# A change to a kernel

A Trainium2 kernel in raw Bass. Each change is traced through the code before it is run; then its result is given, and at the end why.

## The inputs

From the reference program:

~~~python
kernel_name = 'mk_vit_tower_cls_d1_tok_img768_r4_fd944c'
~~~

The reference program's inputs, by name, type and shape:

~~~text
x: float32 [16, 3, 96, 96]
cls_tok: float32 [1, 1, 192]
L0_tok_W: float32 [192, 3, 16, 16]
L0_tok_b: float32 [192]
L0_attn_W_q: float32 [192, 192]
L0_attn_W_k: float32 [192, 192]
L0_attn_W_v: float32 [192, 192]
L0_attn_W_o: float32 [192, 192]
L0_ffn_Wg: float32 [192, 8]
L0_ffn_bg: float32 [8]
L0_ffn_W1: float32 [8, 192, 768]
L0_ffn_b1: float32 [8, 768]
L0_ffn_W2: float32 [8, 768, 192]
L0_ffn_b2: float32 [8, 192]
~~~

## The kernel

This version passes the check below. Parts that the changes do not touch are left out, as marked.

~~~python
import concourse.bass as bass
from concourse import mybir
from contextlib import ExitStack, nullcontext
F32 = mybir.dt.float32
BF16 = mybir.dt.bfloat16
FP16 = mybir.dt.float16
F32R = mybir.dt.float32r
I32 = mybir.dt.int32
U32 = mybir.dt.uint32
ALU = mybir.AluOpType
ACT = mybir.ActivationFunctionType
AX = mybir.AxisListType
IMAGES = 16
SEQ = 37
GROUP = 3
TOK = GROUP * SEQ
N = IMAGES * SEQ
TILES = -(-N // TOK)
ROWS = [min(TOK, N - t * TOK) for t in range(TILES)]
D = 192
DA, DB = 128, D - 128
# ... lines 22 to 28 left out
E = 8
# ... lines 30 to 32 left out
BLK = 128
CAP = -(-N // BLK) * BLK
MAXB = CAP // BLK
SPARE = E * CAP
NB = (2 * N - E) // BLK + E
MINB = -(-2 * N // BLK)
C_TOK, C_GATE, C_IDX, C_X = 0, 1, 3, 3 + E
PAY = C_X + D
XIN = PAY + DB
# ... lines 42 to 48 stand in the diff
FH = F // 2
NB2 = NB + NB % 2
T_EXP, T_ROW, T_TURN, T_LIVE, T_END, T_COLS = 0, NB, 2 * NB, 3 * NB, 3 * NB + 1, 3 * NB + 3
FIRST_PARTS = {"ident": ((128, 128), F32), "image": ((TOK, GROUP), F32)}
REST_PARTS = {
    "ident_half": ((128, 128), BF16), "mask": ((TOK, SEQ + 1), BF16), "head_mask": ((HALF, LH), F32),
    "quad_mask": ((HALF, 2), F32), "pick": ((TOK, SEQ), F32), "w_o": ((HALF, 2, D), F32),
    "w_g": ((HALF + 1, 2, E), F32), "iota": ((1, E), BF16), "before": ((TOK, TOK + 1), BF16),
# ... lines 57 to 65 left out
def words(parts):
    return sum(part_words(shape, dt) for shape, dt in parts.values())
# ... lines 68 to 78 left out
def vit_block(nc, patches, w_tok, tok_rows, w_qkv, rope, packed_first, packed_rest, w1_a, w1_bb, w1_b, b1, w2,
              pad_rows, out):
    xs = nc.dram_tensor("dispatched", (SPARE + BLK, PAY), F32, kind="Internal").ap()
    ctx = ExitStack()
    with ctx:
        def sem(name):
            return ctx.enter_context(nc.semaphore(name))
        bank = [ctx.enter_context(nc.psum_tensor(f"bank{i}", [128, 512], F32)) for i in range(8)]
# ... lines 87 to 89 left out
        keep = Region(nc, start, top)
        first_pack = keep("first_pack", [128, words(FIRST_PARTS)])
        rest_pack = keep("rest_pack", [128, words(REST_PARTS)])
# ... lines 93 to 110 left out
        b1lo_sb = keep("b1lo_sb", [E, F], F32R)
        h = keep("h", [TOK, TILES, D])
        stats = keep("stats", [TOK, TILES, 6])
        mv = keep("mv", [TOK, TILES, 2])
        veps = keep("veps", [TOK, TILES])
        rstd = keep("rstd", [TOK, TILES])
        nhalf = keep("nhalf", [128, 1])
        preload = keep("preload", [128, 1])
        spent_at = keep.at
        aot = keep("aot", [HALF, 2, 2, TOK])
        hn2t = keep("hn2t", [HALF + 1, 2, 2, TOK])
        after_spent = keep.at
        warm = hn2t[0:HALF, 1, 1, 0:64].bitcast(BF16)
        smax = keep("smax", [TOK, UNITS])
        rsum = keep("rsum", [TOK, UNITS])
        pay_at = keep.at
        pay = keep("pay", [TOK, TILES, PAY])
# ... lines 128 to 141 stand in the diff
        table = keep("table", [128, NB])
        tablei = keep("tablei", [128, T_COLS], I32)
        spent = Region(nc, spent_at, after_spent)
        taken = spent("taken", [128, 3, BLK], F32R)
        y = spent("y", [BLK, 2, D])
        b1hi_sb = Region(nc, spent_at, after_spent)("b1hi_sb", [E, F], F32R)
        w_at = keep.at
        we = Region(nc, w_at, top)("we", [128, E, WCOLS], F32R)
# ... lines 150 to 155 left out
        xb2 = moe("xb2", [DB + 2, BLK], F32R)
# ... lines 157 to 172 left out
        early = Region(nc, w_at + EARLY * WCOLS * 4, top)
# ... lines 174 to 204 left out
        hn_ready = sem("hn_ready")
# ... lines 206 to 222 left out
        am_ready = sem("am_ready")
        aot_done = sem("aot_done")
        aot_copied = sem("aot_copied")
        wo_done = sem("wo_done")
        h2_ready = sem("h2_ready")
        lg_done = sem("lg_done")
        gneg_ready = sem("gneg_ready")
        gexp_ready = sem("gexp_ready")
# ... lines 231 to 233 left out
        row_ready = sem("row_ready")
# ... lines 235 to 248 left out
        lo_dve = sem("lo_dve")
        lo_pool = sem("lo_pool")
        early_free = sem("early_free")
# ... lines 252 to 274 left out
        def _(sp):
# ... lines 276 to 285 left out
            def load_raw(e):
                sp.dma_start(raw[e][:, A_LO:A_LO + F], w1_a[:, e, :]).then_inc(w_raw[e], 16)
                sp.dma_start(raw[e][0:DB, B_LO:B_LO + F], w1_b[:, e, :]).then_inc(w_raw[e], 16)
# ... lines 289 to 291 left out
            for e in range(EARLY - 1):
                load_raw(e)
            for s in range(2):
                rows = xs.rearrange("(a p) c -> p a c", p=BLK)[:, s::2, :]
                sp.dma_start(rows, pad_rows[:, s:s + 1, :].to_broadcast([BLK, rows.shape[1], PAY])).then_inc(padded, 16)
            load_raw(EARLY - 1)
            def store_h(t):
                n = ROWS[t]
                sp.wait_ge(h2_ready, t + 1)
# ... lines 301 to 303 left out
            sp.wait_ge(early_free, 1)
            for e in range(EARLY, E):
# ... lines 306 to 308 left out
            def load_block(b):
                row = sp.value_load(tablei[0:1, T_ROW + b:T_ROW + b + 1], min_val=0, max_val=SPARE)
# ... lines 311 to 313 left out
                sp.dma_start(xin[:, b % 2, 0:PAY], xs[bass.ds(row, BLK), :]).then_inc(xin_ld[b % 2], 16)
                sp.dma_start(xin[:, b % 2, PAY:XIN], xs[bass.ds(row, BLK), C_X + DA:PAY]).then_inc(xin_ld[b % 2], 16)
# ... lines 316 to 324 left out
        def _(pool):
            def root(t, rnd):
                n = ROWS[t]
                pool.wait_ge(veps_ready, rnd * TILES + t + 1)
                nc.gpsimd.tensor_tensor(rstd[0:n, t:t + 1], veps[0:n, t:t + 1], nhalf[0:n, :], ALU.pow)\
                    .then_inc(rstd_ready, 1)
            def split_w2(e):
                pool.wait_ge(w2_hi, e + 1)
                hl = we[:, e, W2_HL:WCOLS].rearrange("p (f c) -> p f c", c=2 * D)
                whole = raw[e][:, W2_HL:WCOLS].rearrange("p (f c) -> p f c", c=2 * D)
                nc.gpsimd.tensor_tensor(hl[:, :, D:2 * D], whole[:, :, D:2 * D], hl[:, :, 0:D], ALU.subtract)\
                    .then_inc(lo_pool, 1)
            def split_w1(e):
                pool.wait_ge(w1_hi, e + 1)
                nc.gpsimd.tensor_tensor(we[:, e, A_LO:A_LO + F], raw[e][:, A_LO:A_LO + F], we[:, e, A_HI:A_HI + F],
                                        ALU.subtract)
                nc.gpsimd.tensor_tensor(we[0:DB, e, B_LO:B_LO + F], raw[e][0:DB, B_LO:B_LO + F],
                                        we[0:DB, e, B_HI:B_HI + F], ALU.subtract).then_inc(lo_pool, 1)
            def bias_rows(e0, e1):
                if e1 > EARLY:
# ... lines 345 to 356 stand in the diff
            for t in range(TILES):
                root(t, 0)
            for s in range(2):
                pool.dma_start(out[N + s * BLK:N + s * BLK + BLK, :], pad_rows[:, s, C_X:PAY]).then_inc(added[s], 16)
            pool.wait_ge(ld_const, 16)
            nc.gpsimd.tensor_copy(vp[:, :, :, :, LD].rearrange("p t q i -> p (t q) i"),
                                  image_sb[:, :].unsqueeze(1).to_broadcast([TOK, TILES * QUADS, GROUP]))\
                .then_inc(ones_ready, 1)
            for t in range(TILES):
                n = ROWS[t]
                pool.wait_ge(rope_ready, t + 1)
                nc.gpsimd.tensor_tensor(qk[0:n, t, :], ropec[0:n, t % 2, :], ropes[0:n, t % 2, :], ALU.add)\
                    .then_inc(qk_ready, 1)
            pool.wait_ge(b1_hi, 1)
# ... lines 371 to 393 stand in the diff
            ends_at = [pool.value_load(tablei[0:1, T_END + s:T_END + s + 1], min_val=16 * (MINB // 2),
                                       max_val=8 * NB2 + 16) for s in range(2)]
            for b in range(NB):
                with used(b):
                    if b >= 1:
                        turn = pool.value_load(tablei[0:1, T_TURN + b:T_TURN + b + 1], min_val=16, max_val=8 * NB2 + 16)
                    pool.wait_ge(y_ready, b + 1)
# ... lines 401 to 403 left out
                    pool.indirect_dma_start(out, bass.IndirectOffsetOnAxis(ap=tokblk[:, b:b + 1], axis=0),
                                            y[:, b % 2, :], None, compute_op=ALU.add).then_inc(added[b % 2], 16)
# ... lines 406 to 408 left out
        def _(pe):
# ... lines 410 to 412 left out
            for _ in range(WARM):
                mm(bank[6][:, 0:4 * 128], warm[:, :], warm[:, :].unsqueeze(1).to_broadcast([HALF, 4, 128]), start=True,
                   stop=True)
            pe.wait_ge(ld_w, 16)
            for t in range(TILES):
                n = ROWS[t]
# ... lines 419 to 423 left out
            def normal_t(t):
                n = ROWS[t]
# ... lines 426 to 432 left out
            def project(t):
                n, b = ROWS[t], t % 2
# ... lines 435 to 447 left out
            def fill(bk, times):
                for _ in range(times):
                    mm(bank[bk][:, 0:4 * 128], identh_sb[0:TOK, :],
                       onesh_sb[:, :].unsqueeze(1).to_broadcast([TOK, 4, 128]), start=True, stop=True)
# ... lines 452 to 457 left out
            def qk_t(t):
                n = ROWS[t]
# ... lines 460 to 465 left out
                if t >= 5:
                    pe.wait_ge(row_ready, t - 4)
# ... lines 468 to 472 left out
            def scores(t):
                ni = ROWS[t] // SEQ
                s = bank[0][0:TOK, 0:4 * TOK]
                if t >= 1:
                    pe.wait_ge(less_ready, t)
                whole = s.rearrange("p (u k) -> p u k", k=SEQ) if ni == GROUP else \
                    s.rearrange("p (q c) -> p q c", c=TOK)[:, :, 0:SEQ]
                mm(whole, identh_sb[0:TOK, 0:TOK], mask_sb[:, 0:SEQ].unsqueeze(1).to_broadcast([TOK, QUADS * ni, SEQ]),
                   start=True, stop=False)
                pe.wait_ge(qs_ready, t + 1)
                pe.wait_ge(ks_ready, t + 1)
                for f in range(2):
                    o = s[:, f * 2 * TOK:(f + 1) * 2 * TOK].rearrange("p (q c) -> p q c", c=TOK)
                    for i in range(ni):
                        c = slice(SEQ * i, SEQ * i + SEQ)
                        last = mm(o[:, :, c], qs[:, f, i, :, :].rearrange("p l k -> p (l k)"), ks[:, :, f, c], start=False,
                                  stop=(f == 1 and i == ni - 1))
                last.then_inc(s_done, 1)
            def probs_t(t):
                n = ROWS[t]
                if t >= 1:
                    pe.wait_ge(pt_copied, t)
                else:
                    pe.wait_ge(v_ready, TILES - 1)
                fill(2, 4 if t == 0 else FILL_PROBS)
                pe.wait_ge(p_ready, t + 1)
                for q in range(QUADS):
                    last = tr(bank[2][0:n, TOK * q:TOK * q + TOK], probs[:, q, 0:n], ident_sb[0:TOK, 0:TOK])
                last.then_inc(pt_done, 1)
            def values(t):
                n = ROWS[t]
                ni = n // SEQ
                if t == 0:
                    pe.wait_ge(ones_ready, 1)
                    pe.wait_ge(v_ready, TILES)
                    pe.wait_ge(hnt_copied, TILES)
                else:
                    pe.wait_ge(am_ready, 2 * t)
                fill(3, FILL_VALUES)
                pe.wait_ge(pt_copied, t + 1)
                for q in range(QUADS):
                    o = bank[3 + q // 2][0:TOK, 0:2 * GROUP * PC].rearrange("p (i g c) -> p i g c", g=2, c=PC)
                    last = mm(o[:, 0:ni, q % 2, :], pt[0:n, q, :], vp[0:n, t, q, 0:ni, :], start=True, stop=True)
                    if q % 2 == 1:
# ... lines 517 to 527 stand in the diff
                        c = f * TOK + SEQ * i
                        last = mm(bank[7][0:HALF, c:c + SEQ], am[:, f, i, :, :].rearrange("p g d -> p (g d)"), pick_sb[:, :],
                                  start=True, stop=True)
                last.then_inc(aot_done, 1)
            def out_project(t):
# ... lines 533 to 538 stand in the diff
                last.then_inc(wo_done, 1)
            def gates_t(t):
                n = ROWS[t]
                pe.wait_ge(hn_ready, TILES + t + 1)
                if t >= 1:
                    pe.wait_ge(chosen_ready, t)
                tr(bank[5][0:HALF, 0:n], pay[0:n, t, C_X:C_X + HALF], ident_sb[0:n, 0:n])
                tr(bank[5][0:HALF, TOK:TOK + n], pay[0:n, t, C_X + HALF:PAY], ident_sb[0:n, 0:n])\
                    .then_inc(hnt_done, 1)
            def logits(t):
                n, b = ROWS[t], t % 2
                pe.wait_ge(hnt_copied, TILES + t + 1)
                if t == 0:
                    pe.wait_ge(ones_row, 1)
                    mm(bank[5][0:TOK, IO:IO + E], onesh_sb[0:1, 0:TOK], iota_sb, start=True, stop=True)
                o = bank[5][0:n, LG:LG + E]
                mm(o, hn2t[0:HALF, b, 0, 0:n], wg_sb[0:HALF, 0, :], start=True, stop=False)
                mm(o, hn2t[:, b, 1, 0:n], wg_sb[:, 1, :], start=False, stop=True).then_inc(lg_done, 1)
            def ranks(t):
                n = ROWS[t]
                pe.wait_ge(chosen_ready, t + 1)
                pe.wait_ge(ks_ready, min(TILES, t + 5))
                if t >= 1:
                    pe.wait_ge(row_ready, t)
                o = bank[1][0:n, RK:RK + E]
                for j in range(2):
                    mm(o, before_sb[0:n, 0:n], chosen[0:n, t, j, :], start=(j == 0), stop=False)
                    for u in range(t):
                        mm(o, onesh_sb[0:ROWS[u], 0:n], chosen[0:ROWS[u], u, j, :], start=False, stop=False)
                mm(o, onesh_sb[0:1, 0:n], rowbase_sb, start=False, stop=True).then_inc(rank_done, 1)
            pe.wait_ge(ld_rest, 16)
# ... lines 570 to 578 stand in the diff
                    gates_t(i - 2)
                if i + 1 < TILES:
                    qk_t(i + 1)
# ... lines 582 to 603 stand in the diff
                    last = mm(bank[0][:, 0:E], onesh_sb[0:ROWS[t], :], chosen[0:ROWS[t], t, j, :],
                              start=(t == 0 and j == 0), stop=(t == TILES - 1 and j == 1))
            last.then_inc(count_done, 1)
            fill(3, 12)
            pe.wait_ge(table_ready, 1)
            def block_t(b):
                pe.wait_ge(xin_ld[b % 2], 32 * (b // 2 + 1))
                if b >= 1:
# ... lines 612 to 614 left out
            def layer1(b, expert):
                pe.wait_ge(xlo_ready, b + 1)
                for hf in range(2):
                    if b >= 1:
                        pe.wait_ge(gelu_done, 2 * b - 1 + hf)
                    parts = ((xahi, A_HI), (xalo, A_HI), (xahi, A_LO), (xb1, B_HI), (xb2, B_LO))
                    for i, (x, c) in enumerate(parts):
                        rows = x.shape[0]
                        w = we[0:rows, bass.ds(expert, 1), c + hf * FH:c + hf * FH + FH].rearrange("p e c -> p (e c)")
# ... lines 624 to 645 left out
                    mm(o[:, 0:D], htlo[:, f, :], w, start=False, stop=False)
                pe.wait_ge(gate_ready, b + 1)
                mm(o[:, 0:D], taken[:, b % 3, :], b2hl_sb[:, :], start=False, stop=True).then_inc(l2_done, 1)
            def expert_of(b):
                return pe.value_load(tablei[0:1, T_EXP + b:T_EXP + b + 1], min_val=0, max_val=E - 1)
            fill(3, FILL_TABLE)
            pe.wait_ge(scattered, 32 * TILES)
            fill(3, FILL_LANDED)
# ... lines 654 to 661 stand in the diff
            layer1(0, expert)
            block_t(1)
            used = blocks_in_use(pe)
            for b in range(NB):
                following = expert_of(b + 1) if b + 1 < NB else None
                with used(b):
                    hidden_t(b)
# ... lines 669 to 677 left out
        def _(act):
            fn = nc.scalar.activation
            def normal_copy(t):
                n = ROWS[t]
# ... lines 682 to 684 left out
                fn(hnt[:, t % 2, :, 0:n],
                   bank[4 + t % 2][0:HALF, 0:2 * TOK].rearrange("p (f s) -> p f s", s=TOK)[:, :, 0:n], ACT.Copy)\
                    .then_inc(hnt_copied, 1)
            def v_parts(t):
                n = ROWS[t]
                act.wait_ge(v_done, t + 1)
                for i in range(n // SEQ):
                    last = fn(vp[0:n, t, :, i, 0:LD], bank[2 + t % 2][0:n, 0:D].rearrange("p (q d) -> p q d", d=LD),
                              ACT.Copy, scale=image_sb[0:n, i:i + 1])
                last.then_inc(v_ready, 1)
            def round_w1(e):
                act.wait_ge(w_raw[e], 64)
                fn(we[:, e, A_HI:A_HI + F], raw[e][:, A_LO:A_LO + F], ACT.Copy)
                fn(we[:, e, B_HI:B_HI + F], raw[e][:, B_HI:B_HI + F], ACT.Copy).then_inc(w1_hi, 1)
            def round_w2(e):
                act.wait_ge(w_raw[e], 64)
                hl = we[:, e, W2_HL:WCOLS].rearrange("p (f c) -> p f c", c=2 * D)
                whole = raw[e][:, W2_HL:WCOLS].rearrange("p (f c) -> p f c", c=2 * D)
                fn(hl[:, :, 0:D], whole[:, :, D:2 * D], ACT.Copy).then_inc(w2_hi, 1)
            act.wait_ge(fixed, 1)
            fn(preload[:, :], nhalf[:, :], ACT.Exp)
# ... lines 706 to 708 left out
            for t in range(TILES - 1):
                normal_copy(t + 1)
                v_parts(t)
                if t == 1:
                    act.wait_ge(b1_raw, 16)
                    fn(b1hi_sb[:, :], b1raw_sb[:, :], ACT.Copy).then_inc(b1_hi, 1)
                    act.wait_ge(ld_rest, 16)
                    fn(b2hi_sb[:, :], b2_sb[:, :], ACT.Copy).then_inc(b2_hi, 1)
# ... lines 717 to 720 left out
            def copy_k(t):
                n = ROWS[t]
# ... lines 723 to 728 left out
                for g in range(2):
                    last = fn(ks[:, g, :, 0:n], k, ACT.Copy, scale=quadmask_sb[:, g:g + 1])
                last.then_inc(ks_ready, 1)
            def exps(t):
                n = ROWS[t]
                act.wait_ge(less_ready, t + 1)
                fn(probs[:, :, 0:n], probs[:, :, 0:n], ACT.Exp).then_inc(p_ready, 1)
            def turned(t):
                n = ROWS[t]
                act.wait_ge(pt_done, t + 1)
                if t >= 1:
                    act.wait_ge(pv_done, 2 * t)
                fn(pt[0:n, :, :], bank[2][0:n, 0:4 * TOK].rearrange("p (q s) -> p q s", s=TOK), ACT.Copy)\
                    .then_inc(pt_copied, 1)
            def copy_attended(t):
                n, b = ROWS[t], t % 2
                act.wait_ge(aot_done, t + 1)
                if t >= 2:
                    act.wait_ge(wo_done, t - 1)
                fn(aot[:, b, :, 0:n], bank[7][0:HALF, 0:2 * TOK].rearrange("p (f s) -> p f s", s=TOK)[:, :, 0:n],
                   ACT.Copy).then_inc(aot_copied, 1)
            def copy_h(t):
                n = ROWS[t]
                act.wait_ge(hn_ready, TILES + t + 1)
                fn(h[0:n, t, :], bank[7][0:n, 2 * TOK:2 * TOK + D], ACT.Copy).then_inc(h2_ready, 1)
            def copy_second(t):
                n, b = ROWS[t], t % 2
                act.wait_ge(hnt_done, TILES + t + 1)
                if t >= 2:
                    act.wait_ge(lg_done, t - 1)
                fn(hn2t[0:HALF, b, :, 0:n],
                   bank[5][0:HALF, 0:2 * TOK].rearrange("p (f s) -> p f s", s=TOK)[:, :, 0:n], ACT.Copy)\
                    .then_inc(hnt_copied, 1)
# ... lines 762 to 789 stand in the diff
            def tokens_high(b):
                act.wait_ge(xt_done, b + 1)
                if b >= 1:
                    act.wait_ge(l1_done, 2 * b)
                fn(xahi[:, :], bank[0][:, 0:BLK], ACT.Copy)
                fn(xb1[:, :], bank[0][:, BLK:2 * BLK], ACT.Copy)
                fn(xb2[0:DB, :], bank[0][0:DB, BLK:2 * BLK], ACT.Copy).then_inc(xhi_ready, 1)
            def gelu(b, halves=(0, 1)):
                for hf in halves:
# ... lines 799 to 803 left out
                    fn(hid[:, hf * FH:hf * FH + FH], bank[1 + hf][:, 0:FH], ACT.Gelu).then_inc(gelu_done, 1)
            def hidden_high(b):
                for q, (f0, f1) in enumerate(((0, 4), (4, FC))):
# ... lines 807 to 809 left out
                    fn(hthi[:, f0:f1, :], bank[3 + q][:, 0:(f1 - f0) * 128].rearrange("p (f s) -> p f s", s=128),
                       ACT.Copy).then_inc(hthi_ready, 1)
            def output_cross(b):
# ... lines 813 to 816 left out
                fn(y1[:, :], bank[6 + b % 2][:, D:2 * D], ACT.Copy, scale=gblk[:, b:b + 1]).then_inc(y1_ready, 1)
            fn(preload[:, :], nhalf[:, :], ACT.Gelu)
# ... lines 819 to 834 left out
        def _(dve):
            v = nc.vector
            steps = [0]
            def step(ins):
                steps[0] += 1
                ins.then_inc(dve_step, 1)
                dve.wait_ge(dve_step, steps[0])
            def norm_stats(t, src):
                n = ROWS[t]
                step(v.bn_stats(stats[0:n, t, :], src))
                step(v.bn_aggr(mv[0:n, t, :], stats[0:n, t, :]))
                v.tensor_scalar(veps[0:n, t:t + 1], mv[0:n, t, 1:2], EPS, None, ALU.add).then_inc(veps_ready, 1)
            def norm_apply(t, rnd):
                n = ROWS[t]
                c = slice(t, t + 1)
                dve.wait_ge(rstd_ready, rnd * TILES + t + 1)
                if rnd == 0:
                    v.tensor_scalar(hn[0:n, t, :], h[0:n, t, :], mv[0:n, t, 0:1], rstd[0:n, c], ALU.subtract,
                                    ALU.mult).then_inc(hn_ready, 1)
                    return
                v.tensor_scalar(pay[0:n, t, C_X:PAY], bank[7][0:n, 2 * TOK:2 * TOK + D], mv[0:n, t, 0:1], rstd[0:n, c], ALU.subtract,
                                ALU.mult).then_inc(hn_ready, 1)
            v.memset(warm, 1.0).then_inc(warm_set, 1)
            v.memset(nhalf[:, :], -0.5).then_inc(fixed, 1)
            def split_w1a(e):
                dve.wait_ge(w1_hi, e + 1)
                v.tensor_tensor(we[:, e, A_LO:A_LO + F], raw[e][:, A_LO:A_LO + F], we[:, e, A_HI:A_HI + F],
                                ALU.subtract)
            def split_w1b(e):
                v.tensor_tensor(we[0:DB, e, B_LO:B_LO + F], raw[e][0:DB, B_LO:B_LO + F],
                                we[0:DB, e, B_HI:B_HI + F], ALU.subtract).then_inc(lo_dve, 1)
            def split_w1(e):
                split_w1a(e)
                split_w1b(e)
            for t in range(TILES + 1):
                if t < TILES:
                    n = ROWS[t]
# ... lines 872 to 874 left out
                    v.tensor_tensor(h[0:n, t, :], bank[t][0:n, 0:D], tokrows_sb[0:n, :], ALU.add).then_inc(h_copied, 1)
                    dve.wait_ge(h_copied, t + 1)
                    norm_stats(t, h[0:n, t, :])
                if t >= 1:
                    norm_apply(t - 1, 0)
            def split_w2(e):
                dve.wait_ge(w2_hi, e + 1)
                hl = we[:, e, W2_HL:WCOLS].rearrange("p (f c) -> p f c", c=2 * D)
                whole = raw[e][:, W2_HL:WCOLS].rearrange("p (f c) -> p f c", c=2 * D)
                v.tensor_tensor(hl[:, :, D:2 * D], whole[:, :, D:2 * D], hl[:, :, 0:D], ALU.subtract)\
                    .then_inc(lo_dve, 1)
            def split_b2():
                dve.wait_ge(b2_hi, 1)
                v.scalar_tensor_tensor(out=b2hl_sb[:, :], in0=b2hi_sb[:, :].bitcast(F32), scalar=expertids_sb[:, 0:1],
                                       in1=b2_sb[:, :], op0=ALU.mult, op1=ALU.add).then_inc(b2_split, 1)
            def rope(t):
                n, b = ROWS[t], t % 2
# ... lines 892 to 895 left out
                v.tensor_tensor(ropec[0:n, b, :].rearrange("p (a c) -> p a c", a=2), x,
                                rope_sb[0:n, 0, :].unsqueeze(1).to_broadcast([n, 2, D]), ALU.mult)
                x = bank[6 + b][0:n, 0:2 * D].rearrange("p (c s) -> p c s", s=2)
                turned = ropes[0:n, b, :].rearrange("p (c s) -> p c s", s=2)
                sn = rope_sb[0:n, 1, :].rearrange("p (c s) -> p c s", s=2)
                for a in range(2):
                    for s in range(2):
                        cs = slice(a * D // 2, (a + 1) * D // 2)
                        last = v.tensor_tensor(turned[:, cs, s], x[:, cs, 1 - s], sn[:, :, s], ALU.mult)
                last.then_inc(rope_ready, 1)
            def spread_q(t):
                n = ROWS[t]
# ... lines 908 to 917 left out
                v.tensor_tensor(o, q.unsqueeze(2).to_broadcast([HALF, m, LH, SEQ]),
                                headmask_sb[:, :].unsqueeze(1).unsqueeze(3).to_broadcast([HALF, m, LH, SEQ]), ALU.mult)\
                    .then_inc(qs_ready, 1)
            def less_max(t):
                n = ROWS[t]
                ni = n // SEQ
                u = QUADS * ni
                dve.wait_ge(s_done, t + 1)
                if t >= 1:
                    dve.wait_ge(pt_done, t)
                s = bank[0][0:TOK, 0:4 * TOK]
                p = probs[:, :, :].rearrange("p q c -> p (q c)")
                if ni == GROUP:
                    s, p = (a.rearrange("p (u k) -> p u k", k=SEQ) for a in (s, p))
                else:
                    s, p = (a.rearrange("p (q c) -> p q c", c=TOK)[:, :, 0:SEQ] for a in (s, p))
                step(v.tensor_reduce(smax[:, 0:u], s, AX.X, ALU.max))
                v.tensor_tensor(p, s, smax[:, 0:u].unsqueeze(2).to_broadcast([TOK, u, SEQ]), ALU.subtract)\
                    .then_inc(less_ready, 1)
            def norm_out(t):
                ni = ROWS[t] // SEQ
                o = [bank[3 + f][0:TOK, 0:2 * GROUP * PC].rearrange("p (u c) -> p u c", c=PC) for f in range(2)]
                r = rsum[:, :].rearrange("p (f u) -> p f u", f=2)
                m = 2 * ni
                us = slice(0, m)
                for f in range(2):
                    dve.wait_ge(pv_done, 2 * t + f + 1)
                    last = v.reciprocal(r[:, f, us], o[f][:, us, LD])
                step(last)
                if t >= 1:
                    dve.wait_ge(aot_done, t)
                for f in range(2):
                    for l in range(LH):
                        to = am[:, f, 0:ni, :, l * HD:(l + 1) * HD].rearrange("p i g d -> p (i g) d")
                        last = v.scalar_tensor_tensor(to, o[f][:, us, l * HD:(l + 1) * HD], image_sb[:, l:l + 1],
                                                      r[:, f, us].unsqueeze(2).to_broadcast([TOK, m, HD]),
                                                      op0=ALU.mult, op1=ALU.mult)
                    last.then_inc(am_ready, 1)
            def second_stats(t):
                n = ROWS[t]
                dve.wait_ge(wo_done, t + 1)
                norm_stats(t, bank[7][0:n, 2 * TOK:2 * TOK + D])
            def choose(t):
                n = ROWS[t]
                lg = bank[5][0:n, LG:LG + E]
                idx = pay[0:n, t, C_IDX:C_IDX + E].bitcast(U32)
                dve.wait_ge(lg_done, t + 1)
                v.max(gmax[0:n, t, :], lg)
                v.tensor_reduce(gneg[0:n, t:t + 1], lg, AX.X, ALU.max, negate=True).then_inc(gneg_ready, 1)
                dve.wait_ge(gneg_ready, t + 1)
                step(v.max_index(idx, gmax[0:n, t, :], lg))
                v.tensor_tensor(chosen[0:n, t, :, :], bank[5][0:n, IO:IO + E].unsqueeze(1).to_broadcast([n, 2, E]),
# ... lines 970 to 984 stand in the diff
            rope(2)
            rope(3)
            split_w1a(0)
# ... lines 988 to 998 stand in the diff
                    split_w1b(0)
                    split_b2()
                    dve.wait_ge(b1_lo, 1)
                    v.memset(hn2t[HALF:HALF + 1, :, 1, :], 1.0).then_inc(ones_row, 1)
# ... lines 1003 to 1011 stand in the diff
                    choose(i - 2)
                if i >= 3:
# ... lines 1014 to 1020 stand in the diff
            dve.wait_ge(count_done, 1)
            step(v.tensor_tensor(over[:, :, :], bank[0][:, 0:E].unsqueeze(2).to_broadcast([128, E, MAXB]),
                                 steps_sb[:, :].unsqueeze(1).to_broadcast([128, E, MAXB]), ALU.is_gt))
            step(v.tensor_reduce(blocks[:, :], over[:, :, :], AX.X, ALU.add))
            v.tensor_scalar(rest[:, :], blocks[:, :], -float(BLK), float(CAP), ALU.mult, ALU.add)
            step(v.tensor_tensor(blocks8[:, :, :], lower8_sb[:, :, :],
                                 blocks[:, :].unsqueeze(1).to_broadcast([128, E, E]), ALU.mult))
            step(v.tensor_reduce(ends[:, :], blocks8[:, :, :], AX.X, ALU.add))
            step(v.tensor_tensor(passed[:, 0, :, :], blockids_sb[:, 0:NB].unsqueeze(2).to_broadcast([128, NB, E]),
                                 ends[:, :].unsqueeze(1).to_broadcast([128, NB, E]), ALU.is_ge))
            step(v.tensor_tensor(passed[:, 1, :, :], passed[:, 0, :, :],
                                 rest[:, :].unsqueeze(1).to_broadcast([128, NB, E]), ALU.mult))
            step(v.tensor_reduce(tmp_nb[:, :, :], passed[:, :, :, :], AX.X, ALU.add))
            step(v.scalar_tensor_tensor(out=tmp_nb[:, 1, :], in0=blockids_sb[:, 0:NB], scalar=float(BLK),
                                        in1=tmp_nb[:, 1, :], op0=ALU.mult, op1=ALU.add))
# ... lines 1036 to 1042 left out
            step(v.tensor_tensor(same[:, 1:NB], table[:, 1:NB], table[:, 0:NB - 1], ALU.is_equal))
            step(v.tensor_tensor(same[:, 1:NB], same[:, 1:NB], blockids_sb[:, NB2 + NB + 1:NB2 + 2 * NB], ALU.mult))
            v.tensor_tensor(tablei[:, T_TURN + 1:T_TURN + NB], blockids_sb[:, NB2 + 1:NB2 + NB], same[:, 1:NB],
                            ALU.subtract)
            step(v.tensor_reduce(finals[:, :], inuse[:, :].rearrange("p (c s) -> p s c", s=2), AX.X, ALU.add))
            v.tensor_scalar(tablei[:, T_END:T_END + 2], finals[:, :], 16.0, 16.0, ALU.mult, ALU.add).then_inc(turns_ready, 1)
            for e in range(EARLY, E):
                split_w1(e)
                split_w2(e)
            def tokens_low(b):
                dve.wait_ge(xhi_ready, b + 1)
                v.tensor_tensor(xalo[:, :], bank[0][:, 0:BLK], xahi[:, :], ALU.subtract)
                v.tensor_tensor(xb1[DB:128, :], bank[0][DB:128, BLK:2 * BLK], xb1[DB:128, :], ALU.subtract)\
                    .then_inc(xlo_ready, 1)
            def block_gates(b):
# ... lines 1058 to 1061 left out
                step(v.scalar_tensor_tensor(out=gsel[:, b % 2, :], in0=x[:, C_IDX:C_IDX + 2].bitcast(U32),
                                            scalar=table[:, b:b + 1], in1=x[:, C_GATE:C_GATE + 2],
                                            op0=ALU.is_equal, op1=ALU.mult))
                v.tensor_tensor(gblk[:, b:b + 1], gsel[:, b % 2, 0:1], gsel[:, b % 2, 1:2], ALU.add)\
# ... lines 1066 to 1072 left out
            def output(b):
# ... lines 1074 to 1076 left out
                v.scalar_tensor_tensor(out=y[:, b % 2, :], in0=bank[6 + b % 2][:, 0:D], scalar=gblk[:, b:b + 1],
                                       in1=y1[:, :], op0=ALU.mult, op1=ALU.add).then_inc(y_ready, 1)
# ... lines 1079 to 1091 left out
def packed(parts, arrays):
    import numpy as np
    assert list(parts) == list(arrays)
    rows = []
    for name, (shape, dt) in parts.items():
# ... lines 1097 to 1100 left out
        rows.append(room)
    return np.ascontiguousarray(np.concatenate(rows, axis=1)).view(np.float32)
# ... lines 1103 to 1189 left out
~~~

## The check

Each version is built for the chip and then run in the instruction-level simulator with its race detector on. The run must end, and the outputs must be finite and agree with the reference within bounds. A version can fail by a data race, a semaphore race, a deadlock, NaN or inf, wrong values, a read of memory that it has not written, or a refusal by the build. The simulator fills memory that was never written with NaN and refuses most reads of bytes that still belong to an earlier tile. The race detector takes semaphore waits and drains, with what follows from them, as order. Queue order serves between TensorE's matmuls and transposes, except in the row-tile case below; on another engine it does not order a compute instruction's write after an earlier compute instruction's read, whatever the distance. It also counts as data races, when nothing orders them, two engines on one PSUM bank and 32-partition quadrant, reads included; two matmuls from different row tiles of one tiling mode into one bank and quadrant; and two Pool instructions in which different Q7 cores both read or both write the same 16 partitions, the cores being counted from each operand's start partition. A wait on an engine's compute instruction covers its earlier compute instructions. Most reads of SBUF or PSUM bytes last written under another tensor's name are refused, padding included.

## Change 1, to the kernel above

~~~diff
--- before.py
+++ after.py
@@ -42,7 +42,8 @@
 A_HI, A_LO, B_HI, B_LO, W2_HL = 0, F, 2 * F, 3 * F, 4 * F
 WCOLS = 4 * F + FC * 2 * D
 EARLY = 6
-LG, IO, RK = 2 * TOK, 2 * TOK + E, 2 * TOK
+LG, IO, GX, RK = 2 * TOK, 2 * TOK + E, 2 * TOK + 2 * E, 2 * TOK
+GC = E + 2
 PC = LD + 1
 FILL_PROBS, FILL_VALUES, FILL_ATTENDED, FILL_TABLE, FILL_LANDED, FILL_FIRST = 1, 1, 2, 20, 7, 5
 WARM = 10
@@ -128,14 +129,11 @@
         b1raw_sb = Region(nc, pay_at, keep.at)("b1raw_sb", [E, F])
         gmax = keep("gmax", [TOK, TILES, 8])
         gneg = keep("gneg", [TOK, TILES])
-        gexp = keep("gexp", [TOK, TILES, 8])
-        gsum = keep("gsum", [TOK, TILES])
+        gexp = bank[5][0:TOK, GX:GX + GC * TILES].rearrange("p (t c) -> p t c", c=GC)
         grec = keep("grec", [TOK, TILES])
         chosen = keep("chosen", [TOK, TILES, 2, E], BF16)
         b2hi_sb = keep("b2hi_sb", [128, D], F32R)
         b2hl_sb = keep("b2hl_sb", [128, D], F32R)
-        rowsel = keep("rowsel", [TOK, 2, 2, E])
-        rowf = keep("rowf", [TOK, TILES, 2])
         rowu = keep("rowu", [TOK, TILES, 2], U32)
         blocks = keep("blocks", [128, E])
         ends = keep("ends", [128, E])
@@ -345,12 +343,12 @@
                     pool.wait_ge(early_free, 1)
                 pool.dma_start(we[DB:DB + 1, e0:e1, B_LO:B_LO + F], b1[e0:e1, :]).then_inc(b1_rows, 16)
                 pool.dma_start(we[DB + 1:DB + 2, e0:e1, B_LO:B_LO + F], b1lo_sb[e0:e1, :]).then_inc(b1_rows, 16)
-            def dispatch(t):
+            def dispatch(t, choices=(0, 1)):
                 n = ROWS[t]
                 pool.wait_ge(row_ready, t + 1)
                 if t == 0:
                     pool.wait_ge(padded, 32)
-                for j in range(2):
+                for j in choices:
                     pool.indirect_dma_start(xs, bass.IndirectOffsetOnAxis(ap=rowu[0:n, t, j:j + 1], axis=0),
                                             pay[0:n, t, :], None).then_inc(scattered, 16)
             pool.wait_ge(fixed, 1)
@@ -371,23 +369,21 @@
             nc.gpsimd.tensor_tensor(b1lo_sb[:, :], b1raw_sb[:, :], b1hi_sb[:, :], ALU.subtract).then_inc(b1_lo, 1)
             pool.wait_ge(b1_lo, 1)
             bias_rows(0, EARLY)
-            for t in range(TILES):
-                if t < 3:
-                    split_w1(t + 1)
-                    root(t, 1)
-                    split_w2(t + 1)
-                if t == 3:
-                    split_w1(4)
-                if t == 4:
-                    split_w2(4)
-                if t == 5:
-                    split_w1(5)
-                if t >= 3:
-                    root(t, 1)
-                    dispatch(t - 3)
-            bias_rows(EARLY, E)
+            for t in range(3):
+                split_w1(t + 1)
+                root(t, 1)
+                split_w2(t + 1)
+            split_w1(4)
+            root(3, 1)
+            dispatch(0)
+            split_w2(4)
+            root(4, 1)
+            dispatch(1)
+            dispatch(2)
+            root(5, 1)
             for t in range(TILES - 3, TILES):
                 dispatch(t)
+            bias_rows(EARLY, E)
             pool.wait_ge(out_first, 16 * TILES)
             used = blocks_in_use(pool)
             pool.wait_ge(turns_ready, 1)
@@ -517,11 +513,9 @@
                         last.then_inc(pv_done, 1)
             def attended_t(t):
                 ni = ROWS[t] // SEQ
-                if t >= 1:
-                    pe.wait_ge(h2_ready, t)
-                else:
+                if t == 0:
                     pe.wait_ge(rope_ready, TILES)
-                fill(7, FILL_ATTENDED)
+                fill(2, FILL_ATTENDED)
                 for f in range(2):
                     pe.wait_ge(am_ready, 2 * t + f + 1)
                     for i in range(ni):
@@ -533,6 +527,8 @@
                 n, b = ROWS[t], t % 2
                 o = bank[7][0:n, 2 * TOK:2 * TOK + D]
                 pe.wait_ge(aot_copied, t + 1)
+                if t >= 1:
+                    pe.wait_ge(h2_ready, t)
                 mm(o, ident_sb[0:n, 0:n], h[0:n, t, :], start=True, stop=False)
                 for f in range(2):
                     last = mm(o, aot[:, b, f, 0:n], wo_sb[:, f, :], start=False, stop=(f == 1))
@@ -570,9 +566,8 @@
             fill(0, 3)
             qk_t(0)
             project(TILES - 1)
-            for i in range(TILES + 1):
-                if i < TILES:
-                    scores(i)
+            for i in range(TILES):
+                scores(i)
                 if i >= 1:
                     attended_t(i - 1)
                 if i >= 2:
@@ -582,22 +577,23 @@
                 if i >= 1:
                     out_project(i - 1)
                 if i >= 2:
-                    if i == TILES:
-                        fill(0, 3)
                     logits(i - 2)
-                if i < TILES:
-                    probs_t(i)
+                probs_t(i)
                 if i >= 3:
                     ranks(i - 3)
-                if i < TILES:
-                    values(i)
-            fill(0, 4)
+                values(i)
+            ranks(TILES - 3)
+            gates_t(TILES - 2)
+            attended_t(TILES - 1)
+            logits(TILES - 2)
+            out_project(TILES - 1)
+            fill(2, 2)
             ranks(TILES - 2)
-            fill(0, 4)
+            fill(2, 3)
             gates_t(TILES - 1)
-            fill(0, 2)
+            fill(2, 1)
             logits(TILES - 1)
-            fill(0, 4)
+            fill(2, 2)
             ranks(TILES - 1)
             for t in range(TILES):
                 for j in range(2):
@@ -654,8 +650,8 @@
             pe.wait_ge(early_free, 1)
             block_t(0)
             fill(3, FILL_FIRST)
-            pe.wait_ge(lo_dve, 7)
-            pe.wait_ge(lo_pool, 9)
+            pe.wait_ge(lo_dve, 8)
+            pe.wait_ge(lo_pool, 8)
             pe.wait_ge(b1_rows, 64)
             pe.wait_ge(b2_split, 1)
             expert = expert_of(0)
@@ -762,28 +758,33 @@
             def gate_exp(t):
                 n = ROWS[t]
                 act.wait_ge(gneg_ready, t + 1)
-                fn(gexp[0:n, t, :], gmax[0:n, t, :], ACT.Exp, bias=gneg[0:n, t:t + 1],
-                   accum_out=gsum[0:n, t:t + 1]).then_inc(gexp_ready, 1)
+                fn(gexp[0:n, t, 0:E], gmax[0:n, t, :], ACT.Exp, bias=gneg[0:n, t:t + 1],
+                   accum_out=gexp[0:n, t, E:E + 1]).then_inc(gexp_ready, 1)
             copy_k(0)
             v_parts(TILES - 1)
-            for i in range(TILES + 2):
-                if i >= 2:
-                    copy_h(i - 2)
-                if 1 <= i <= TILES:
+            for i in range(TILES):
+                if i >= 1:
                     copy_attended(i - 1)
                 if i >= 2:
                     copy_second(i - 2)
-                if i < TILES:
-                    exps(i)
+                exps(i)
                 if i + 1 < TILES:
                     copy_k(i + 1)
-                if i < TILES:
-                    turned(i)
+                turned(i)
                 if i >= 2:
                     gate_exp(i - 2)
                 if i + 1 < EARLY:
                     round_w1(i + 1)
+                if i >= 1:
+                    copy_h(i - 1)
+                if i + 1 < EARLY:
                     round_w2(i + 1)
+            copy_second(TILES - 2)
+            copy_attended(TILES - 1)
+            gate_exp(TILES - 2)
+            copy_h(TILES - 1)
+            copy_second(TILES - 1)
+            gate_exp(TILES - 1)
             for e in range(EARLY, E):
                 round_w2(e)
                 round_w1(e)
@@ -970,15 +971,16 @@
                                 idx[:, 0:2].unsqueeze(2).to_broadcast([n, 2, E]), ALU.is_equal)\
                     .then_inc(chosen_ready, 1)
             def rows(t):
-                n, b = ROWS[t], t % 2
+                n = ROWS[t]
                 dve.wait_ge(gexp_ready, t + 1)
-                step(v.reciprocal(grec[0:n, t:t + 1], gsum[0:n, t:t + 1]))
+                step(v.reciprocal(grec[0:n, t:t + 1], gexp[0:n, t, E:E + 1]))
                 v.tensor_scalar(pay[0:n, t, C_GATE:C_GATE + 2], gexp[0:n, t, 0:2], grec[0:n, t:t + 1], None, ALU.mult)
+                rowsel = bank[1][0:n, RK + E:RK + 3 * E].rearrange("p (j e) -> p j e", e=E)
                 dve.wait_ge(rank_done, t + 1)
-                step(v.tensor_tensor(rowsel[0:n, b, :, :], chosen[0:n, t, :, :],
+                step(v.tensor_tensor(rowsel, chosen[0:n, t, :, :],
                                      bank[1][0:n, RK:RK + E].unsqueeze(1).to_broadcast([n, 2, E]), ALU.mult))
-                step(v.tensor_reduce(rowf[0:n, t, :], rowsel[0:n, b, :, :], AX.X, ALU.add))
-                v.tensor_copy(rowu[0:n, t, :], rowf[0:n, t, :]).then_inc(row_ready, 1)
+                with nc.allow_low_precision("row numbers are whole and small"):
+                    v.tensor_reduce(rowu[0:n, t, :], rowsel, AX.X, ALU.add).then_inc(row_ready, 1)
             dve.wait_ge(ld_rope, 16)
             rope(0)
             rope(1)
@@ -988,11 +990,10 @@
             rope(4)
             spread_q(0)
             rope(TILES - 1)
-            for i in range(TILES + 1):
+            for i in range(TILES):
                 if i >= 1:
                     norm_out(i - 1)
-                if i < TILES:
-                    less_max(i)
+                less_max(i)
                 if i + 1 < TILES:
                     spread_q(i + 1)
                 if i == 0:
@@ -1003,9 +1004,6 @@
                     v.tensor_copy(pay[:, :, C_TOK].bitcast(U32), tokids_sb)
                 if i == 1:
                     split_w2(0)
-                if i == TILES:
-                    dve.wait_ge(aot_done, TILES)
-                    v.memset(xb2[DB:DB + 2, :].bitcast(F32), 1.0).then_inc(early_free, 1)
                 if i >= 1:
                     second_stats(i - 1)
                 if i >= 2:
@@ -1014,7 +1012,16 @@
                     rows(i - 3)
                 if i >= 1:
                     norm_apply(i - 1, 1)
+            norm_out(TILES - 1)
+            rows(TILES - 3)
+            split_w1a(EARLY - 1)
+            dve.wait_ge(aot_done, TILES)
+            v.memset(xb2[DB:DB + 2, :].bitcast(F32), 1.0).then_inc(early_free, 1)
+            choose(TILES - 2)
+            split_w1b(EARLY - 1)
+            second_stats(TILES - 1)
             rows(TILES - 2)
+            norm_apply(TILES - 1, 1)
             split_w2(EARLY - 1)
             choose(TILES - 1)
             rows(TILES - 1)
~~~

### Trace

1. The hunks, in order.
   - Constants: GX = 2*TOK + 2*E and GC = E + 2 are new.
   - Buffers: `gexp` moves from SBUF into bank[5]. `gsum`, `rowsel` and `rowf` are removed.
   - `dispatch` takes a `choices` argument. The Pool loop is unrolled and `bias_rows(EARLY, E)` moves to the end.
   - `attended_t` loses its `h2_ready` wait, which moves to `out_project`. Its fill goes to bank 2.
   - The PE loop loses its trip TILES, and a written-out tail with fills on bank 2 replaces it.
   - The `lo_dve` and `lo_pool` thresholds become 8 and 8.
   - ACT: `gate_exp` writes bank 5, its accumulator included. `copy_h` moves into trip i-1, and there is a tail.
   - DVE: `rows` reads `gexp` from bank 5, puts `rowsel` in bank 1 and reduces straight into `rowu`. The tail is reordered, and split_w1(5) moves from Pool to DVE.

2. Sizes. N = 16*37 = 592 and TOK = 111, so TILES = 6 and the last tile has 37 rows. LG = 222, IO = 230, GX = 238. `gexp` spans 238 to 238 + 10*6 = 298, below 512 columns. `rowsel` in bank 1 spans RK+8 = 230 to 246. Both fit and neither overlaps LG, IO or RK. Every new PSUM write is F32, and `rowsel` takes one PSUM input, since `chosen` is in SBUF. The u32 reduce sits under `allow_low_precision`. These operands look legal.

3. Do the split counts match the waits? DVE does expert 0 (2 increments), expert 5 (2) and experts 6 and 7 (4), which makes 8. Pool does experts 1 to 4, two each, which makes 8. The lines `pe.wait_ge(lo_dve, 8)` and `pe.wait_ge(lo_pool, 8)` agree.

4. Can the new order deadlock?
   - Pool reaches root(3,1) after split_w1(4), which needs w1_hi 5. ACT issues round_w1(4) at i=3, ahead of copy_h(2). copy_h(2) needs norm_apply(2,1), served by root(2,1), which needs only w2_hi 4 and w1_hi 4 through the earlier splits.
   - dispatch(0) precedes root(4,1) and needs rows(0), which DVE does at i=3.
   - root(5,1) follows dispatch(2), which needs rows(2) at DVE i=5. norm_apply(5,1) is in the tail after that.
   - PE tail: ranks(3) needs choose(3), done at i=5. gates_t(4) needs norm_apply(4,1), also at i=5. out_project(5) needs h2_ready 5 from copy_h(4) at ACT i=5.
   - DVE tail: choose(4) follows logits(4). rows(4) needs gate_exp(4), which ACT issues before copy_h(5).

   No cycle shows in the printed lines.

5. Who else is in bank 5 when `gate_exp` writes it? The write is `fn(gexp[0:n, t, 0:E], gmax[0:n, t, :], ACT.Exp, ...)`, and its only wait is `act.wait_ge(gneg_ready, t + 1)`. In `choose(t)` DVE runs `v.max`, then the reduce with `.then_inc(gneg_ready, 1)`, then waits on it itself. It goes on to `step(v.max_index(idx, gmax[0:n, t, :], lg))` with lg = bank[5] columns 222 to 230. The `chosen` tensor_tensor follows, reading bank[5] columns 230 to 238. Both readers come after the increment that releases ACT.

6. Is there some other order between them? Take t = 0. DVE runs choose(0) at i=2. ACT at i=2 runs copy_attended(1), copy_second(0), exps(2), copy_k(3), turned(2), gate_exp(0). turned(2) waits on `pt_done` 3, from probs_t(2), which waits on p_ready 3 from exps(2) after less_max(2). less_max(2) precedes choose(0) on DVE. So nothing ACT has waited on lies after max_index(0).

   In the other direction, max_index does not wait for `gexp_ready`; that wait is in `rows(t)`, a trip later. ACT's write of bank 5 and DVE's read of bank 5 on partitions 0 to 110 therefore stand unordered.

   At t = 5 ACT runs `copy_second(TILES - 1)` then `gate_exp(TILES - 1)`, released by gneg_ready 6, with max_index(5) and the `chosen` compare again just behind that increment. The same holds there on partitions 0 to 36.

   Before the change `gexp` and `gsum` were in SBUF, so ACT read only `gmax` and `gneg`, which DVE had finished. The Trainium skill's page on PSUM says two engines on one bank and 32-partition quadrant collide even at disjoint columns. The columns differ here, but the bank and the quadrants do not.

7. A second place in bank 5: `rows(t)` reads `gexp` from bank 5 on DVE while PE may write bank 5 for a later tile. At i=3 DVE runs choose(1) then rows(0). PE's gates_t(2) comes at i=4 and waits on hn_ready 9, which follows rows(1) on DVE. In the tail, rows(3) comes after norm_apply(4,1), the instruction that releases gates_t(4). gates_t(4) also waits on chosen_ready 4, from choose(3), which precedes rows(3). PE's transposes into bank 5 can thus meet the `reciprocal` and `tensor_scalar` reads of gexp in rows(3), unless ranks help. rows(3) itself waits on rank_done 4, but only after those reads, and that orders nothing for gates_t(4). This pair is exposed too.

8. Bank 7 after the moved wait. For t >= 1 `attended_t(t)` now writes bank[7] columns 0 to 222 with only am_ready 2t+f+1 as its own guard. DVE's norm_out(t) follows norm_apply(t-1,1), so DVE's readers are covered. ACT's `copy_h(t-1)` reads bank[7] columns 222 to 414 at ACT trip t, after turned(t). values(t) needs turned(t), and norm_out(t) needs values(t); neither needs copy_h(t-1). scores(t+1) needs copy_k(t+1), which also precedes copy_h(t-1) on ACT. The wait `pe.wait_ge(h2_ready, t)` now comes only in out_project, after the write. PE's write and ACT's read of bank 7 are unordered.

9. The new fills on bank 2: in the tail, `fill(2, 2)` follows values(5), which waited on pt_copied 6, so ACT's read of bank 2 is done. In trip i, fill(2, FILL_ATTENDED) follows values(i-1), which waited on pt_copied i. Bank 2 is clean.

10. Weighing. The build checks traced here close, no deadlock appears, and the counts agree. The first unordered pair met is `gate_exp(0)` writing bank 5 against `max_index` and the `chosen` compare reading it. The bank 7 pair (copy_h against attended_t) and the rows(3) pair are of the same kind. A race detector that counts engine pairs per bank and quadrant should report a PSUM conflict, so the forecast is a data race.

Verdict before the run: it fails with a data race (chance of passing: 4 in 100).

### Result

The version failed with a data race.

~~~text
PsumBankConflict: PSUM bank conflict (core 0): PE WRITE(bank7) and the earlier Activation READ(bank7) both use PSUM bank 7, partitions 0-31, and nothing orders them: the earlier instruction is Activation instruction #45 and engine PE is only synchronized with Activation instructions through #42.
Prior Instruction I-4091 : ACT Activation wait:S[hn_ready]>=7 out=[dt.float32@h_52_set:[[1152, 111], [1, 192]]] in=[dt.float32@bank7_set+222:[[512, 111], [1, 192]], 0, 1, 0] func=ActivationFunctionType.Copy  update:S[h2_ready]++1
Current Instruction I-1226 :  PE Matmult wait:S[am_ready]>=3 out=[dt.float32@bank7_set:[[512, 96], [1, 37]]] in=[dt.float32@rest_pack_50_set+104:[[1144, 111], [1, 37]], dt.float32@am_123_set:[[576, 111], [1, 96]]] start_tensor_calc=True stop_tensor_calc=True tile_size=(128, 128) tile_position=(0, 0) 
~~~

## Trying a fix

Step 8 found it: Activation #45, update h2_ready, is copy_h(0) reading bank7+222; the PE Matmult waiting am_ready>=3 is attended_t(1), synchronized only through #42. Its h2_ready wait must precede that write. Steps 5 to 7 expose bank 5; gexp belongs in SBUF, accumulator column included.

~~~diff
--- before.py
+++ after.py
@@ -43,5 +43,5 @@
 WCOLS = 4 * F + FC * 2 * D
 EARLY = 6
-LG, IO, GX, RK = 2 * TOK, 2 * TOK + E, 2 * TOK + 2 * E, 2 * TOK
+LG, IO, RK = 2 * TOK, 2 * TOK + E, 2 * TOK
 GC = E + 2
 PC = LD + 1
@@ -130,5 +130,5 @@
         gmax = keep("gmax", [TOK, TILES, 8])
         gneg = keep("gneg", [TOK, TILES])
-        gexp = bank[5][0:TOK, GX:GX + GC * TILES].rearrange("p (t c) -> p t c", c=GC)
+        gexp = keep("gexp", [TOK, TILES, GC])
         grec = keep("grec", [TOK, TILES])
         chosen = keep("chosen", [TOK, TILES, 2, E], BF16)
@@ -517,4 +517,6 @@
                     pe.wait_ge(rope_ready, TILES)
                 fill(2, FILL_ATTENDED)
+                if t >= 1:
+                    pe.wait_ge(h2_ready, t)
                 for f in range(2):
                     pe.wait_ge(am_ready, 2 * t + f + 1)
@@ -528,6 +530,4 @@
                 o = bank[7][0:n, 2 * TOK:2 * TOK + D]
                 pe.wait_ge(aot_copied, t + 1)
-                if t >= 1:
-                    pe.wait_ge(h2_ready, t)
                 mm(o, ident_sb[0:n, 0:n], h[0:n, t, :], start=True, stop=False)
                 for f in range(2):
~~~

copy_h(t-1) now ends before attended_t(t) touches bank 7; it sits in ACT trip t, ahead of nothing that needs attended_t(t), so no cycle appears. With gexp in SBUF, bank 5 has its old users and order. The 240 bytes of gexp fit inside the 392 that the change freed. The remaining risk is rowsel in bank 1, which row_ready and rank_done should order, and the reordered tails, whose waits partly rest on left-out lines. Chance of passing: 84 in 100.

The patched version passed the check.

The pass bears out the restored `h2_ready` wait, which cures the reported pair; the patched version was not run on a chip. No run tested the `gexp` hunk alone. The patch gives up `gexp` in bank 5 and the later wait. The forecast's "ahead of nothing that needs attended_t(t)" is false: `copy_attended(t)` follows `copy_h(t-1)` on ACT; nothing in front of `copy_h(t-1)` needs it. The forecast's caution about the tails rested partly on left-out lines.

## Why change 1 failed

The deciding rule is in the check's text and on the Trainium skill's PSUM page: two engines conflict by bank and 32-partition quadrant, disjoint columns included. Before the change, `pe.wait_ge(h2_ready, t)` at the head of `attended_t` ordered its writes after `copy_h(t-1)`.

A chip would be exposed too. The page has a TensorE write and a ScalarE read there at once raise `PSUM_COLLISION`, with wrong data read. Whether the two overlap in time was not run.

The trace in hindsight. Step 8 found the reported pair, but step 10 ranked another first. Step 10's "The first unordered pair met is `gate_exp(0)`" is false: the message names `copy_h(0)` against `attended_t(1)` in bank 7.

Step 4's "needs only w2_hi 4 and w1_hi 4" is false. Before root(2,1) Pool has run split_w2(1) and split_w2(2), which wait for `w2_hi` 2 and 3; split_w2(3) comes later, so the need is w2_hi 3.

Step 7's "waits on hn_ready 9, which follows rows(1)" is false: `norm_apply(2,1)` runs at DVE i=3, after rows(0) and before rows(1).

The bank 5 pairs of steps 5, 6 and 7 follow from the printed code, though the run stopped before settling them; for t = 0 in step 6 the order also passes through `copy_k`, part of which is left out, while the pair at t = 5 needs no left-out line. The patched version has none of them, since `gexp`, with its accumulator column, is in SBUF.

To carry over. When a wait is moved later on an engine's queue, list each PSUM access it used to precede and check, by bank and 32-partition quadrant and not by column, that the remaining waits still order that access against every access of another engine there, reads and writes alike.
